# A change to a kernel

A Trainium2 kernel in Tile for eight cores. Each change is traced through the code before it is run; then its result is given, and at the end why.

## The inputs

From the reference program:

~~~python
kernel_name = 'mk_flamingo_gated_d1_seqx_r2_16b317'
~~~

The reference program's inputs, by name, type and shape, before any split over the cores:

~~~text
x: bfloat16 [16, 256, 1024]
ctx_1024: bfloat16 [16, 256, 512]
mask_Bx1x2048_ff1: bfloat16 [16, 1, 1024]
mask_Bx1x1024_ff1: bfloat16 [16, 1, 512]
g_xattn: bfloat16 [1]
g_ffn: bfloat16 [1]
L0_xattn_wq: bfloat16 [256, 256]
L0_xattn_bq: bfloat16 [256]
L0_xattn_wk: bfloat16 [256, 256]
L0_xattn_bk: bfloat16 [256]
L0_xattn_wv: bfloat16 [256, 256]
L0_xattn_bv: bfloat16 [256]
L0_xattn_wo: bfloat16 [256, 256]
L0_xattn_bo: bfloat16 [256]
L0_xattn_gamma: bfloat16 [256]
L0_xattn_beta: bfloat16 [256]
L0_ffn_w1: bfloat16 [1024, 1024]
L0_ffn_w3: bfloat16 [1024, 1024]
L0_ffn_w2: bfloat16 [1024, 1024]
L0_ffn_wr: bfloat16 [8, 1024]
~~~

## The kernel

This version passes the check below. Lines that stand in the diff are not repeated here, as marked.

~~~python
import numpy as np
import ml_dtypes
import concourse.bass as bass
import concourse.tile as tile
from concourse import mybir
from concourse.libnrt import CoreAddress, get_dma_mask_from_physical, logical_to_physical_core_id
AF = mybir.ActivationFunctionType
ALU = mybir.AluOpType
AX = mybir.AxisListType
BF = mybir.dt.bfloat16
F32 = mybir.dt.float32
ENG = mybir.EngineType
EPS = 1e-5
CORES = ("core_a", "core_b", "hbm")
def input_shard_spec():
    return {
        "x": (CORES, None, None),
        "ctx_1024": (CORES, None, None),
        "mask_Bx1x2048_ff1": (CORES, None, None),
        "mask_Bx1x1024_ff1": (CORES, None, None),
        "L0_ffn_w1": (CORES, None),
# ... lines 22 to 144 stand in the diff
        with tc.collective(
            replica_groups=[list(range(8))],
            shared_outs=[*[w[:] for w in wTb], recv[:], *[u[:] for u in urecv]],
# ... lines 148 to 332 stand in the diff
                    for c in range(2):
                        lo = 8 if (b == 0 and c == 0) else 0
# ... lines 335 to 338 stand in the diff
~~~

## The check

Each version is built for the chip and then run in the instruction-level simulator with its race detector on. The run must end, and the outputs must be finite and agree with the reference within bounds. A version can fail by a data race, a semaphore race, a deadlock, NaN or inf, wrong values, a read of memory that it has not written, or a refusal by the build. The simulator fills memory that was never written with NaN and refuses most reads of bytes that still belong to an earlier tile. Tile gives a tile its slot at its first write; tiles of one tag take their slots in the order in which the code first writes them, while other ready work may be reordered; a deadlock over slots is found when the kernel is built.

## Change 1, to the kernel above

~~~diff
--- before.py
+++ after.py
@@ -22,123 +22,236 @@
         "L0_ffn_w3": (CORES, None),
         "L0_ffn_w2": (CORES, None),
     }
+def _rank0_route(arm):
+    lg = arm.logical
+    base = lg - lg % 8
+    dst = logical_to_physical_core_id(base, arm.node_id_4)
+    mine = get_dma_mask_from_physical(int(arm) % 128, dst)
+    tot = sum(
+        bin(get_dma_mask_from_physical(logical_to_physical_core_id(base + q, arm.node_id_4), dst)).count("1")
+        for q in range(1, 8)
+    )
+    ca = CoreAddress.from_physical(dst)
+    return lg % 8, dict(pid=ca.pnc, routing_id=ca.rid, dma_engine_mask=mine), tot
 def kernel(tc, ins, outs):
     nc = tc.nc
     out = outs[0]
     x, ctx = ins["x"], ins["ctx_1024"]
     mask, mcond = ins["mask_Bx1x2048_ff1"], ins["mask_Bx1x1024_ff1"]
-    ident_np = np.eye(128, dtype=ml_dtypes.bfloat16)
-    cen = (np.eye(256) - 1.0 / 256).reshape(2, 128, 256).transpose(1, 0, 2)
-    cen_np = np.ascontiguousarray(cen).astype(ml_dtypes.bfloat16)
+    cen = (np.eye(256) - 1.0 / 256).reshape(2, 128, 256).transpose(1, 0, 2).reshape(128, 512)
+    c16_np = np.concatenate([np.eye(128), cen], 1).astype(ml_dtypes.bfloat16)
     bm = np.where((np.arange(128)[:, None] // 32) == (np.arange(128)[None, :] // 32), 0.0, -1e30)
-    bm_np = np.ascontiguousarray(np.stack([bm, bm], 1)).astype(np.float32)
-    iota_np = np.tile(np.arange(8, dtype=np.float32), (128, 1))
-    consts = dict(
-        ident=nc.inline_tensor(ident_np, name="c_ident"),
-        cen=nc.inline_tensor(cen_np, name="c_cen"),
-        bm=nc.inline_tensor(bm_np, name="c_bm"),
-        iota=nc.inline_tensor(iota_np, name="c_iota"),
-    )
+    c32_np = np.concatenate([bm, bm, np.tile(np.arange(8.0), (128, 1))], 1).astype(np.float32)
+    c16_d = nc.inline_tensor(c16_np, name="c16")
+    c32_d = nc.inline_tensor(c32_np, name="c32")
     with (
         tc.tile_pool(name="per", bufs=1) as P,
         tc.tile_pool(name="wk", bufs=2) as K,
-        tc.tile_pool(name="ps", bufs=8, space=bass.MemoryType.PSUM) as PS,
+        tc.tile_pool(name="psm", bufs=2, space=bass.MemoryType.PSUM) as PSM,
+        tc.tile_pool(name="psz", bufs=3, space=bass.MemoryType.PSUM) as PSZ,
+        tc.tile_pool(name="psh", bufs=3, space=bass.MemoryType.PSUM) as PSH,
     ):
-        def ps(shape, dt, name):
-            return PS.tile(shape, dt, name=name, tag="ps")
+        def pm(shape, dt, name):
+            return PSM.tile(shape, dt, name=name, tag="m")
+        def pz(shape, dt, name):
+            return PSZ.tile(shape, dt, name=name, tag="z")
+        def ph(shape, dt, name):
+            return PSH.tile(shape, dt, name=name, tag="h")
+        nc.scalar.preload_act_table_set("natural_log_exp_and_others")
         ctx_sb = P.tile([128, 2, 2, 512], BF, name="ctx_sb")
         x_sb = P.tile([128, 2, 2, 1024], BF, name="x_sb", tag="xh")
         wst = P.tile([128, 4, 2, 256], BF, name="wst")
         rows = P.tile([16, 128], BF, name="rows")
-        ident = P.tile([128, 128], BF, name="ident")
-        cen_sb = P.tile([128, 2, 256], BF, name="cen_sb")
-        bm_sb = P.tile([128, 2, 128], F32, name="bm_sb")
-        iota_sb = P.tile([128, 8], F32, name="iota_sb")
+        c16 = P.tile([128, 640], BF, name="c16")
+        c32 = P.tile([128, 264], F32, name="c32")
         qkb = P.tile([1, 512], BF, name="qkb")
         mask_bc = P.tile([128, 2, 1024], BF, name="mask_bc")
+        mrow = P.tile([16, 128], BF, name="mrow")
         g2 = P.tile([128, 2], BF, name="g2")
-        wnat = P.tile([128, 3, 1024], BF, name="wnat")
+        wnat = [P.tile([128, 1024], BF, name=f"wnat{i}") for i in range(3)]
         wr_nat = P.tile([8, 1024], BF, name="wr_nat")
-        for i, n in enumerate(("wq", "wk", "wo", "wv")):
-            e = nc.sync if i % 2 == 0 else nc.scalar
+        ident = c16[:, 0:128]
+        cen_sb = c16[:, 128:640].rearrange("p (c o) -> p c o", c=2)
+        bm_sb = c32[:, 0:256].rearrange("p (g e) -> p g e", g=2)
+        iota_sb = c32[:, 256:264]
+        def wload(e, i, n):
             e.dma_start(out=wst[:, i], in_=ins["L0_xattn_" + n][:].rearrange("(oc p) c -> p oc c", p=128))
-        nc.sync.dma_start(out=ctx_sb[:, 0], in_=ctx[0].rearrange("(cc p) t -> p cc t", p=128))
-        nc.sync.dma_start(out=ident[:], in_=consts["ident"][:, :])
-        nc.sync.dma_start(out=x_sb[:, 0], in_=x[0].rearrange("(cc p) t -> p cc t", p=128))
-        nc.sync.dma_start(out=qkb[0:1, 0:256], in_=ins["L0_xattn_bq"][:].unsqueeze(0))
-        nc.sync.dma_start(out=qkb[0:1, 256:512], in_=ins["L0_xattn_bk"][:].unsqueeze(0))
+        def bload(e, dst, src):
+            e.dma_start(out=dst, in_=src.rearrange("(cc p) t -> p cc t", p=128))
+        wload(nc.sync, 0, "wq")
+        wload(nc.scalar, 1, "wk")
+        bload(nc.sync, ctx_sb[:, 0], ctx[0])
+        nc.scalar.dma_start(out=c16[:], in_=c16_d[:, :])
+        nc.gpsimd.dma_start(out=qkb[0:1, 0:256], in_=ins["L0_xattn_bq"][:].unsqueeze(0))
+        nc.gpsimd.dma_start(out=qkb[0:1, 256:512], in_=ins["L0_xattn_bk"][:].unsqueeze(0))
+        nc.gpsimd.dma_start(out=rows[8:16, :], in_=mcond[:].rearrange("b o (j p) -> (b o j) p", p=128))
+        bload(nc.sync, x_sb[:, 0], x[0])
         for i, n in enumerate(("bv", "bo", "gamma", "beta")):
             nc.gpsimd.dma_start(out=rows[2 * i : 2 * i + 2, :], in_=ins["L0_xattn_" + n][:].rearrange("(a p) -> a p", p=128))
-        nc.gpsimd.dma_start(out=rows[8:16, :], in_=mcond[:].rearrange("b o (j p) -> (b o j) p", p=128))
+        nc.gpsimd.dma_start(out=mrow[:], in_=mask[:].rearrange("b o (j p) -> (b o j) p", p=128))
         nc.gpsimd.dma_start(out=g2[:, 0:1], in_=ins["g_xattn"][:].partition_broadcast(128))
         nc.gpsimd.dma_start(out=g2[:, 1:2], in_=ins["g_ffn"][:].partition_broadcast(128))
-        nc.sync.dma_start(out=cen_sb[:], in_=consts["cen"][:, :, :])
-        nc.sync.dma_start(out=bm_sb[:], in_=consts["bm"][:, :, :])
-        nc.sync.dma_start(out=wnat[:, 0], in_=ins["L0_ffn_w1"][:, :])
-        nc.sync.dma_start(out=ctx_sb[:, 1], in_=ctx[1].rearrange("(cc p) t -> p cc t", p=128))
-        nc.sync.dma_start(out=x_sb[:, 1], in_=x[1].rearrange("(cc p) t -> p cc t", p=128))
+        nc.sync.dma_start(out=wnat[0][:], in_=ins["L0_ffn_w1"][:, :])
+        wload(nc.sync, 2, "wo")
+        wload(nc.sync, 3, "wv")
+        bload(nc.sync, ctx_sb[:, 1], ctx[1])
+        nc.sync.dma_start(out=c32[:], in_=c32_d[:, :])
+        nc.sync.dma_start(out=wnat[1][:], in_=ins["L0_ffn_w3"][:, :])
+        bload(nc.sync, x_sb[:, 1], x[1])
         for b in range(2):
             nc.sync.dma_start(out=mask_bc[:, b], in_=mask[b, 0].partition_broadcast(128))
-        nc.sync.dma_start(out=wnat[:, 1], in_=ins["L0_ffn_w3"][:, :])
-        nc.sync.dma_start(out=wnat[:, 2], in_=ins["L0_ffn_w2"][:, :])
         nc.sync.dma_start(out=wr_nat[:], in_=ins["L0_ffn_wr"][:, :])
-        nc.sync.dma_start(out=iota_sb[:], in_=consts["iota"][:, :])
-        ones_bf = P.tile([128, 128], BF, name="ones_bf")
-        nc.vector.memset(ones_bf[:], 1.0 / 256)
+        nc.sync.dma_start(out=wnat[2][:], in_=ins["L0_ffn_w2"][:, :])
         one_row = P.tile([1, 128], BF, name="one_row")
         nc.vector.memset(one_row[:], 1.0)
         eps_t = P.tile([128, 1], F32, name="eps_t")
         nc.vector.memset(eps_t[:], EPS)
-        th = P.tile([128, 2], F32, name="th")
-        nc.scalar.activation(th[:], g2[:], AF.Tanh)
-        cols_ps = ps([128, 16], BF, "cols_ps")
-        nc.tensor.transpose(cols_ps[:], rows[:], ident[0:16, 0:16])
-        cols = P.tile([128, 16], BF, name="cols")
-        nc.vector.tensor_copy(cols[:], cols_ps[:])
-        mc = P.tile([128, 8], F32, name="mc")
-        nc.vector.tensor_copy(mc[:], cols_ps[:, 8:16])
-        thg = P.tile([128, 4], F32, name="thg")
-        nc.vector.tensor_scalar(thg[:], cols[:, 4:8], th[:, 0:1], None, ALU.mult)
         wst6 = P.tile([128, 8, 6], F32, name="wst6")
         wmv = P.tile([128, 8, 2], F32, name="wmv")
         wrs = P.tile([128, 8], F32, name="wrs")
         wn = P.tile([128, 4, 2, 256], BF, name="wn")
-        for i in range(4):
-            for oc in range(2):
-                nc.vector.bn_stats(wst6[:, 2 * i + oc], wst[:, i, oc])
-                nc.vector.bn_aggr(wmv[:, 2 * i + oc], wst6[:, 2 * i + oc])
-        nc.scalar.activation(wrs[:], wmv[:, :, 1], AF.Ln, bias=eps_t[:])
-        nc.scalar.activation(wrs[:], wrs[:], AF.Exp, scale=-0.5)
-        for i in range(4):
-            for oc in range(2):
-                k = 2 * i + oc
-                nc.vector.tensor_scalar(wn[:, i, oc], wst[:, i, oc], wmv[:, k, 0:1], wrs[:, k : k + 1], ALU.subtract, ALU.mult)
-        wqk_ps = ps([128, 2, 512], BF, "wqk_ps")
+        def wstd(lo):
+            for k in range(lo * 2, lo * 2 + 4):
+                nc.vector.bn_stats(wst6[:, k], wst[:, k // 2, k % 2])
+                nc.vector.bn_aggr(wmv[:, k], wst6[:, k])
+            ks = slice(lo * 2, lo * 2 + 4)
+            nc.scalar.activation(wrs[:, ks], wmv[:, ks, 1], AF.Ln, bias=eps_t[:])
+            nc.scalar.activation(wrs[:, ks], wrs[:, ks], AF.Exp, scale=-0.5)
+            for k in range(lo * 2, lo * 2 + 4):
+                nc.vector.tensor_scalar(wn[:, k // 2, k % 2], wst[:, k // 2, k % 2], wmv[:, k, 0:1], wrs[:, k : k + 1], ALU.subtract, ALU.mult)
+        wqkT = P.tile([128, 2, 512], BF, name="wqkT")
+        woT = P.tile([128, 2, 256], BF, name="woT")
+        wstd(0)
+        wqk_ps = pz([128, 2, 512], BF, "wqk_ps")
         for i in range(2):
             for oc in range(2):
                 for cc in range(2):
-                    nc.tensor.transpose(wqk_ps[:, cc, i * 256 + oc * 128 : i * 256 + oc * 128 + 128], wn[:, i, oc, cc * 128 : cc * 128 + 128], ident[:])
-        wqkT = P.tile([128, 2, 512], BF, name="wqkT")
+                    nc.tensor.transpose(wqk_ps[:, cc, i * 256 + oc * 128 : i * 256 + oc * 128 + 128], wn[:, i, oc, cc * 128 : cc * 128 + 128], ident)
         nc.vector.tensor_copy(wqkT[:], wqk_ps[:])
-        woc_ps = ps([128, 2, 256], F32, "woc_ps")
-        for dc in range(2):
-            for oc in range(2):
-                nc.tensor.matmul(woc_ps[:, dc], lhsT=wn[:, 2, oc, dc * 128 : dc * 128 + 128], rhs=cen_sb[:, oc], start=(oc == 0), stop=(oc == 1))
-        woT = P.tile([128, 2, 256], BF, name="woT")
-        nc.scalar.copy(woT[:], woc_ps[:])
+        cols_ps = pm([128, 32], BF, "cols_ps")
+        nc.tensor.transpose(cols_ps[:, 0:16], rows[:], ident[0:16, 0:16])
+        nc.tensor.transpose(cols_ps[:, 16:32], mrow[:], ident[0:16, 0:16])
+        cols = P.tile([128, 16], BF, name="cols")
+        nc.vector.tensor_copy(cols[:], cols_ps[:, 0:16])
+        mc = P.tile([128, 24], F32, name="mc")
+        nc.vector.tensor_copy(mc[:], cols_ps[:, 8:32])
+        def qk_stage(b):
+            qk = K.tile([128, 4, 512], BF, name="qk", tag="qk")
+            for j in range(4):
+                q_ps = pm([128, 512], F32, "q_ps")
+                for c in range(2):
+                    nc.tensor.matmul(q_ps[:], lhsT=ctx_sb[:, b, c, j * 128 : j * 128 + 128], rhs=wqkT[:, c], start=(c == 0), stop=False)
+                nc.tensor.matmul(q_ps[:], lhsT=one_row[:], rhs=qkb[:], start=False, stop=True)
+                nc.scalar.activation(qk[:, j], q_ps[:], AF.Copy, scale=mc[:, b * 4 + j : b * 4 + j + 1])
+            return qk
+        def sm_stage(qk):
+            s_ps = pm([128, 2, 128], F32, "s_ps")
+            for g in range(2):
+                for j in range(4):
+                    nc.tensor.matmul(s_ps[:, g], lhsT=qk[:, j, g * 128 : g * 128 + 128], rhs=qk[:, j, 256 + g * 128 : 256 + g * 128 + 128], start=(j == 0), stop=(j == 3))
+            sm = K.tile([128, 2, 128], F32, name="sm", tag="sm", bufs=3)
+            nc.vector.tensor_tensor(sm[:], s_ps[:], bm_sb, ALU.add)
+            mx = K.tile([128, 2], F32, name="mx")
+            nc.vector.reduce_max(mx[:], sm[:], axis=AX.X)
+            nc.vector.tensor_scalar(mx[:], mx[:], -1.0 / 90.0, None, ALU.mult)
+            pe = K.tile([128, 2, 128], F32, name="pe", tag="sm", bufs=3)
+            se = K.tile([128, 2], F32, name="se")
+            for g in range(2):
+                nc.scalar.activation(pe[:, g], sm[:, g], AF.Exp, bias=mx[:, g : g + 1], scale=1.0 / 90.0, accum_out=se[:, g : g + 1])
+            nc.vector.reciprocal(se[:], se[:])
+            pb = K.tile([128, 2, 128], BF, name="pb")
+            for g in range(2):
+                nc.vector.tensor_scalar(pb[:, g], pe[:, g], se[:, g : g + 1], None, ALU.mult)
+            return pb
+        def xn_stage(b):
+            xs6 = K.tile([128, 2, 2, 6], F32, name="xs6")
+            xmv = K.tile([128, 2, 2], F32, name="xmv")
+            for c in range(2):
+                for h in range(2):
+                    nc.vector.bn_stats(xs6[:, c, h], x_sb[:, b, c, h * 512 : h * 512 + 512])
+                nc.vector.bn_aggr(xmv[:, c], xs6[:, c])
+            xr = K.tile([128, 2], F32, name="xr")
+            nc.scalar.activation(xr[:], xmv[:, :, 1], AF.Ln, bias=eps_t[:])
+            nc.scalar.activation(xr[:], xr[:], AF.Exp, scale=-0.5)
+            xn = K.tile([128, 2, 1024], BF, name="xn", tag="xn")
+            for c in range(2):
+                nc.vector.tensor_scalar(xn[:, c], x_sb[:, b, c], xmv[:, c, 0:1], xr[:, c : c + 1], ALU.subtract, ALU.mult)
+            return xn
+        def xb_stage(b):
+            xb = K.tile([128, 2, 1024], BF, name="xb", tag="xb")
+            for o in range(2):
+                nc.gpsimd.tensor_scalar(xb[:, o], mask_bc[:, b], thg[:, 2 + o : 3 + o], None, ALU.mult)
+                nc.gpsimd.tensor_tensor(xb[:, o], xb[:, o], x_sb[:, b, o], ALU.add)
+            return xb
+        def m_stage(pb):
+            a_ps = pm([128, 2, 256], F32, "a_ps")
+            for g in range(2):
+                nc.tensor.matmul(a_ps[:, g], lhsT=pb[:, g], rhs=woT[:, g], start=True, stop=True)
+            at = K.tile([128, 2, 256], BF, name="at")
+            nc.vector.tensor_copy(at[:], a_ps[:])
+            m_ps = pm([128, 2, 256], F32, "m_ps")
+            for c in range(2):
+                for g in range(2):
+                    nc.tensor.matmul(m_ps[:, c], lhsT=wn[:, 3, g, c * 128 : c * 128 + 128], rhs=at[:, g], start=(g == 0), stop=False)
+                nc.tensor.matmul(m_ps[:, c], lhsT=ident, rhs=cen_sb[:, c], start=False, stop=True)
+            mt = K.tile([128, 2, 256], BF, name="mt")
+            nc.scalar.copy(mt[:], m_ps[:])
+            b_ps = pm([1, 256], F32, "b_ps")
+            for g in range(2):
+                nc.tensor.matmul(b_ps[:], lhsT=cols[:, g : g + 1], rhs=at[:, g], start=(g == 0), stop=False)
+            for g in range(2):
+                nc.tensor.matmul(b_ps[:], lhsT=cols[:, 2 + g : 3 + g], rhs=cen_sb[:, g], start=False, stop=(g == 1))
+            brow = K.tile([1, 2, 256], BF, name="brow")
+            for q in range(2):
+                nc.vector.tensor_copy(brow[:, q], b_ps[:])
+            return mt, brow
+        def z_stage(b, mt, brow, xn):
+            yT = K.tile([128, 8, 256], BF, name="yT")
+            for jj in range(4):
+                z_ps = pz([128, 2, 256], F32, "z_ps")
+                nc.tensor.matmul(z_ps[:], lhsT=one_row[:], rhs=brow[:], start=True, stop=False)
+                for q in range(2):
+                    j = 2 * jj + q
+                    for c in range(2):
+                        nc.tensor.matmul(z_ps[:, q], lhsT=xn[:, c, j * 128 : j * 128 + 128], rhs=mt[:, c], start=False, stop=(q == 1 and c == 1))
+                z6 = K.tile([128, 2, 6], F32, name="z6")
+                zmv = K.tile([128, 2, 2], F32, name="zmv")
+                for q in range(2):
+                    nc.vector.bn_stats(z6[:, q], z_ps[:, q])
+                    nc.vector.bn_aggr(zmv[:, q], z6[:, q])
+                zr = K.tile([128, 2], F32, name="zr")
+                nc.scalar.activation(zr[:], zmv[:, :, 1], AF.Ln, bias=eps_t[:])
+                nc.scalar.activation(zr[:], zr[:], AF.Exp, scale=-0.5)
+                nc.vector.tensor_tensor(zr[:], zr[:], mc[:, 8 + b * 8 + 2 * jj : 10 + b * 8 + 2 * jj], ALU.mult)
+                for q in range(2):
+                    nc.scalar.activation(yT[:, 2 * jj + q], z_ps[:, q], AF.Copy, scale=zr[:, q : q + 1])
+            return yT
+        x1 = P.tile([128, 2, 2, 1024], BF, name="x1")
+        xT = P.tile([128, 8, 512], BF, name="xT")
+        def x1_stage(b, yT, xb):
+            xsum = K.tile([128, 2], F32, name="xsum")
+            xm2 = K.tile([128, 2], F32, name="xm2")
+            junk = K.tile([128, 1024], BF, name="junk", bufs=1)
+            for o in range(2):
+                y_ps = pz([128, 8, 128], BF, "y_ps")
+                for j in range(8):
+                    nc.tensor.transpose(y_ps[:, j], yT[:, j, o * 128 : o * 128 + 128], ident)
+                nc.vector.scalar_tensor_tensor(x1[:, b, o], y_ps[:].rearrange("p j t -> p (j t)"), thg[:, o : o + 1], xb[:, o], ALU.mult, ALU.add, accum_out=xsum[:, o : o + 1])
+                nc.vector.tensor_scalar(xsum[:, o : o + 1], xsum[:, o : o + 1], -1.0 / 1024, None, ALU.mult)
+                nc.scalar.activation(junk[:], x1[:, b, o], AF.Square, bias=xsum[:, o : o + 1], accum_out=xm2[:, o : o + 1])
+            yr = K.tile([128, 2], F32, name="yr")
+            nc.scalar.activation(yr[:], xm2[:], AF.Ln, bias=eps_t[:], scale=1.0 / 1024)
+            nc.scalar.activation(yr[:], yr[:], AF.Exp, scale=-0.5)
+            xn2 = K.tile([128, 2, 1024], BF, name="xn2", tag="xn")
+            for c in range(2):
+                nc.vector.tensor_scalar(xn2[:, c], x1[:, b, c], xsum[:, c : c + 1], yr[:, c : c + 1], ALU.add, ALU.mult)
+                xt_ps = pm([128, 8, 128], BF, "xt_ps")
+                for k in range(8):
+                    nc.tensor.transpose(xt_ps[:, k], xn2[:, c, k * 128 : k * 128 + 128], ident)
+                e = nc.vector.tensor_copy if c == 0 else nc.scalar.copy
+                e(xT[:, :, b * 256 + c * 128 : b * 256 + c * 128 + 128], xt_ps[:])
         wTs = [P.tile([128, 8, 128], BF, name=f"wTs{i}") for i in range(3)]
         wTb = [P.tile([128, 8, 8, 128], BF, name=f"wTb{i}") for i in range(3)]
-        for i in range(3):
-            t_ps = ps([128, 8, 128], BF, "t_ps")
-            for k in range(8):
-                nc.tensor.transpose(t_ps[:, k], wnat[:, i, k * 128 : k * 128 + 128], ident[:])
-            nc.any.tensor_copy(wTs[i][:], t_ps[:])
-        wr_ps = ps([128, 8, 8], BF, "wr_ps")
-        for k in range(8):
-            nc.tensor.transpose(wr_ps[:, k], wr_nat[:, k * 128 : k * 128 + 128], ident[0:8, 0:8])
-        wrT = P.tile([128, 8, 8], BF, name="wrT")
-        nc.vector.tensor_copy(wrT[:], wr_ps[:])
-        x1 = P.tile([128, 2, 2, 1024], BF, name="x1")
         recv = P.tile([128, 7, 2, 2, 1024], BF, name="recv")
         usend = P.tile([128, 2, 32], F32, name="usend")
         urecv = [P.tile([128, 8, 32], F32, name=f"urecv{h}") for h in range(2)]
@@ -148,185 +261,135 @@
             sems=7,
         ) as cc_:
             s_w, s_x, s_u = cc_.sems[0:3], cc_.sems[3:5], cc_.sems[5:7]
-            for i in range(3):
+            def w_bcast(i, e):
+                t_ps = ph([128, 8, 128], BF, "t_ps")
+                for k in range(8):
+                    nc.tensor.transpose(t_ps[:, k], wnat[i][:, k * 128 : k * 128 + 128], ident)
+                e(wTs[i][:], t_ps[:])
                 inc = cc_.remote_dma_broadcast_einops(wTb[i][:], wTs[i][:], remote_sem=s_w[i], repeat="R p k d -> S p R k d")
                 cc_.wait_inc(s_w[i], inc, acquire=[wTb[i][:]])
-            xT = P.tile([128, 8, 512], BF, name="xT")
-            for b in range(2):
-                qk = K.tile([128, 4, 512], BF, name="qk", tag="qk")
-                for j in range(4):
-                    q_ps = ps([128, 512], F32, "q_ps")
-                    for c in range(2):
-                        nc.tensor.matmul(q_ps[:], lhsT=ctx_sb[:, b, c, j * 128 : j * 128 + 128], rhs=wqkT[:, c], start=(c == 0), stop=False)
-                    nc.tensor.matmul(q_ps[:], lhsT=one_row[:], rhs=qkb[:], start=False, stop=True)
-                    nc.scalar.activation(qk[:, j], q_ps[:], AF.Copy, scale=mc[:, b * 4 + j : b * 4 + j + 1])
-                s_ps = ps([128, 2, 128], F32, "s_ps")
-                for g in range(2):
-                    for j in range(4):
-                        nc.tensor.matmul(s_ps[:, g], lhsT=qk[:, j, g * 128 : g * 128 + 128], rhs=qk[:, j, 256 + g * 128 : 256 + g * 128 + 128], start=(j == 0), stop=(j == 3))
-                sm = K.tile([128, 2, 128], F32, name="sm", tag="sm", bufs=3)
-                nc.vector.tensor_tensor(sm[:], s_ps[:], bm_sb[:], ALU.add)
-                mx = K.tile([128, 2], F32, name="mx")
-                nc.vector.reduce_max(mx[:], sm[:], axis=AX.X)
-                nc.vector.tensor_scalar(mx[:], mx[:], -1.0 / 90.0, None, ALU.mult)
-                pe = K.tile([128, 2, 128], F32, name="pe", tag="sm", bufs=3)
-                se = K.tile([128, 2], F32, name="se")
-                for g in range(2):
-                    nc.scalar.activation(pe[:, g], sm[:, g], AF.Exp, bias=mx[:, g : g + 1], scale=1.0 / 90.0, accum_out=se[:, g : g + 1])
-                nc.vector.reciprocal(se[:], se[:])
-                pb = K.tile([128, 2, 128], BF, name="pb")
-                for g in range(2):
-                    nc.vector.tensor_scalar(pb[:, g], pe[:, g], se[:, g : g + 1], None, ALU.mult)
-                a_ps = ps([128, 2, 256], F32, "a_ps")
-                for g in range(2):
-                    nc.tensor.matmul(a_ps[:, g], lhsT=pb[:, g], rhs=woT[:, g], start=True, stop=True)
-                at = K.tile([128, 2, 256], BF, name="at")
-                nc.vector.tensor_copy(at[:], a_ps[:])
-                xs6 = K.tile([128, 2, 2, 6], F32, name="xs6")
-                xmv = K.tile([128, 2, 2], F32, name="xmv")
-                for c in range(2):
-                    for h in range(2):
-                        nc.vector.bn_stats(xs6[:, c, h], x_sb[:, b, c, h * 512 : h * 512 + 512])
-                    nc.vector.bn_aggr(xmv[:, c], xs6[:, c])
-                xr = K.tile([128, 2], F32, name="xr")
-                nc.scalar.activation(xr[:], xmv[:, :, 1], AF.Ln, bias=eps_t[:])
-                nc.scalar.activation(xr[:], xr[:], AF.Exp, scale=-0.5)
-                mhi = K.tile([128, 2], BF, name="mhi")
-                mlo = K.tile([128, 2], BF, name="mlo")
-                nc.vector.tensor_scalar(mhi[:], xmv[:, :, 0], -1.0, None, ALU.mult)
-                nc.vector.scalar_tensor_tensor(mlo[:], xmv[:, :, 0], -1.0, mhi[:], ALU.mult, ALU.subtract)
-                m_ps = ps([128, 2, 256], F32, "m_ps")
-                for c in range(2):
-                    for g in range(2):
-                        nc.tensor.matmul(m_ps[:, c], lhsT=wn[:, 3, g, c * 128 : c * 128 + 128], rhs=at[:, g], start=(g == 0), stop=False)
-                    nc.tensor.matmul(m_ps[:, c], lhsT=ident[:], rhs=cen_sb[:, c], start=False, stop=True)
-                mt = K.tile([128, 2, 256], BF, name="mt")
-                for c in range(2):
-                    nc.scalar.activation(mt[:, c], m_ps[:, c], AF.Copy, scale=xr[:, c : c + 1])
-                b_ps = ps([128, 2], F32, "b_ps")
-                for o in range(2):
-                    osl = slice(o * 128, o * 128 + 128)
-                    mm = []
-                    for c in range(2):
-                        mm += [(at[:, c, osl], cols[:, c : c + 1]), (cen_sb[:, c, osl], cols[:, 2 + c : 3 + c]),
-                               (mt[:, c, osl], mhi[:, c : c + 1]), (mt[:, c, osl], mlo[:, c : c + 1])]
-                    for i, (l, r) in enumerate(mm):
-                        nc.tensor.matmul(b_ps[:, o : o + 1], lhsT=l, rhs=r, start=(i == 0), stop=(i == len(mm) - 1))
-                bias = K.tile([128, 2], F32, name="bias")
-                nc.vector.tensor_copy(bias[:], b_ps[:])
-                xb = K.tile([128, 2, 1024], BF, name="xb", tag="xb")
-                for o in range(2):
-                    nc.vector.scalar_tensor_tensor(xb[:, o], mask_bc[:, b], thg[:, 2 + o : 3 + o], x_sb[:, b, o], ALU.mult, ALU.add)
-                for h in range(2):
-                    hs = slice(h * 512, h * 512 + 512)
-                    z = []
-                    v_ps = ps([128, 512], F32, "v_ps")
-                    for o in range(2):
-                        z_ps = ps([128, 512], F32, f"z_ps{o}")
-                        for c in range(2):
-                            nc.tensor.matmul(z_ps[:], lhsT=mt[:, c, o * 128 : o * 128 + 128], rhs=x_sb[:, b, c, hs], start=(c == 0), stop=(c == 1))
-                        sq = K.tile([128, 512], BF, name=f"sq{o}", tag="sq", bufs=3)
-                        nc.scalar.activation(sq[:], z_ps[:], AF.Square, bias=bias[:, o : o + 1])
-                        nc.tensor.matmul(v_ps[:], lhsT=ones_bf[:], rhs=sq[:], start=(o == 0), stop=(o == 1))
-                        z.append(z_ps)
-                    rs = K.tile([128, 512], F32, name="rs")
-                    nc.scalar.activation(rs[:], v_ps[:], AF.Ln, bias=eps_t[:])
-                    nc.scalar.activation(rs[:], rs[:], AF.Exp, scale=-0.5)
-                    nc.gpsimd.tensor_tensor(rs[:], rs[:], mask_bc[:, b, hs], ALU.mult)
-                    for o in range(2):
-                        y = K.tile([128, 512], F32, name=f"y{o}", tag="y")
-                        nc.vector.scalar_tensor_tensor(y[:], z[o][:], bias[:, o : o + 1], rs[:], ALU.add, ALU.mult)
-                        nc.vector.scalar_tensor_tensor(x1[:, b, o, hs], y[:], thg[:, o : o + 1], xb[:, o, hs], ALU.mult, ALU.add)
-                ys6 = K.tile([128, 2, 2, 6], F32, name="ys6")
-                ymv = K.tile([128, 2, 2], F32, name="ymv")
-                for c in range(2):
-                    for h in range(2):
-                        nc.vector.bn_stats(ys6[:, c, h], x1[:, b, c, h * 512 : h * 512 + 512])
-                    nc.vector.bn_aggr(ymv[:, c], ys6[:, c])
-                yr = K.tile([128, 2], F32, name="yr")
-                nc.scalar.activation(yr[:], ymv[:, :, 1], AF.Ln, bias=eps_t[:])
-                nc.scalar.activation(yr[:], yr[:], AF.Exp, scale=-0.5)
-                xn2 = K.tile([128, 2, 1024], BF, name="xn2", tag="qk")
-                for c in range(2):
-                    nc.vector.tensor_scalar(xn2[:, c], x1[:, b, c], ymv[:, c, 0:1], yr[:, c : c + 1], ALU.subtract, ALU.mult)
-                    xt_ps = ps([128, 8, 128], BF, "xt_ps")
-                    for k in range(8):
-                        nc.tensor.transpose(xt_ps[:, k], xn2[:, c, k * 128 : k * 128 + 128], ident[:])
-                    nc.vector.tensor_copy(xT[:, :, b * 256 + c * 128 : b * 256 + c * 128 + 128], xt_ps[:])
+            def send_x1(b):
                 for arm in tc.SwitchCoreId([ENG.Pool], n=128):
-                    lg = arm.logical
-                    r = lg % 8
-                    dst = logical_to_physical_core_id(lg - r, arm.node_id_4)
-                    me = int(arm) % 128
-                    ca = CoreAddress.from_physical(dst)
-                    msk = get_dma_mask_from_physical(me, dst)
+                    r, route, tot = _rank0_route(arm)
                     if r == 0:
-                        tot = sum(
-                            bin(get_dma_mask_from_physical(logical_to_physical_core_id(lg + q, arm.node_id_4), dst)).count("1")
-                            for q in range(1, 8)
-                        )
                         cc_.wait_inc(s_x[b], tot, acquire=[recv[:, :, b]])
                     else:
-                        cc_.remote_dma(recv[:, r - 1, b], x1[:, b], remote_sem=s_x[b], pid=ca.pnc, routing_id=ca.rid, dma_engine_mask=msk)
-            lg_ps = ps([128, 4, 8], F32, "lg_ps")
-            for t in range(4):
-                for k in range(8):
-                    nc.tensor.matmul(lg_ps[:, t], lhsT=xT[:, k, t * 128 : t * 128 + 128], rhs=wrT[:, k], start=(k == 0), stop=(k == 7))
-            lgs = P.tile([128, 4, 8], F32, name="lgs")
-            nc.vector.tensor_copy(lgs[:], lg_ps[:])
-            mx8 = P.tile([128, 4, 8], F32, name="mx8")
-            ix8 = P.tile([128, 4, 8], mybir.dt.uint32, name="ix8")
-            for t in range(4):
-                nc.vector.max(mx8[:, t], lgs[:, t])
-                nc.vector.max_index(ix8[:, t], mx8[:, t], lgs[:, t])
-            ixf = P.tile([128, 4, 2], F32, name="ixf")
-            nc.vector.tensor_copy(ixf[:], ix8[:, :, 0:2])
-            gd = P.tile([128, 4], F32, name="gd")
-            nc.vector.tensor_tensor(gd[:], mx8[:, :, 0], mx8[:, :, 1], ALU.subtract)
-            gt = P.tile([128, 4], F32, name="gt")
-            nc.scalar.activation(gt[:], gd[:], AF.Tanh, scale=0.5)
-            gg = P.tile([128, 2, 4], F32, name="gg")
-            nc.vector.tensor_scalar(gg[:, 0], gt[:], 0.5, 0.5, ALU.mult, ALU.add)
-            nc.vector.tensor_scalar(gg[:, 1], gt[:], -0.5, 0.5, ALU.mult, ALU.add)
-            oh = P.tile([128, 2, 4, 8], F32, name="oh")
+                        cc_.remote_dma(recv[:, r - 1, b], x1[:, b], remote_sem=s_x[b], **route)
+            w_bcast(0, nc.scalar.copy)
+            qk0 = qk_stage(0)
+            th = P.tile([128, 2], F32, name="th")
+            nc.vector.tensor_scalar(th[:], g2[:], 2.0, 60.0, ALU.mult, ALU.min)
+            nc.scalar.activation(th[:], th[:], AF.Exp)
+            nc.vector.tensor_scalar(th[:], th[:], 1.0, None, ALU.add)
+            nc.vector.reciprocal(th[:], th[:])
+            nc.vector.tensor_scalar(th[:], th[:], -2.0, 1.0, ALU.mult, ALU.add)
+            thg = P.tile([128, 4], F32, name="thg")
+            nc.vector.tensor_scalar(thg[:], cols[:, 4:8], th[:, 0:1], None, ALU.mult)
+            wstd(2)
+            woc_ps = pz([128, 2, 256], F32, "woc_ps")
+            for dc in range(2):
+                for oc in range(2):
+                    nc.tensor.matmul(woc_ps[:, dc], lhsT=wn[:, 2, oc, dc * 128 : dc * 128 + 128], rhs=cen_sb[:, oc], start=(oc == 0), stop=(oc == 1))
+            nc.scalar.copy(woT[:], woc_ps[:])
+            pb0 = sm_stage(qk0)
+            xn0 = xn_stage(0)
+            mt0, brow0 = m_stage(pb0)
+            w_bcast(1, nc.vector.tensor_copy)
+            xb0 = xb_stage(0)
+            yT0 = z_stage(0, mt0, brow0, xn0)
+            qk1 = qk_stage(1)
+            pb1 = sm_stage(qk1)
+            x1_stage(0, yT0, xb0)
+            send_x1(0)
+            xn1 = xn_stage(1)
+            mt1, brow1 = m_stage(pb1)
+            xb1 = xb_stage(1)
+            wr_ps = pm([128, 8, 8], BF, "wr_ps")
+            for k in range(8):
+                nc.tensor.transpose(wr_ps[:, k], wr_nat[:, k * 128 : k * 128 + 128], ident[0:8, 0:8])
+            wrT = P.tile([128, 8, 8], BF, name="wrT")
+            nc.vector.tensor_copy(wrT[:], wr_ps[:])
+            yT1 = z_stage(1, mt1, brow1, xn1)
+            x1_stage(1, yT1, xb1)
+            w_bcast(2, nc.vector.tensor_copy)
+            send_x1(1)
+            h1 = [K.tile([128, 8, 256], BF, name=f"h1_{b}", tag="xb") for b in range(2)]
+            h2 = P.tile([128, 4, 1024], BF, name="h2", tag="xh")
             G = P.tile([128, 4, 8], BF, name="G")
-            for t in range(4):
-                for q in range(2):
-                    nc.vector.tensor_scalar(oh[:, q, t], iota_sb[:], ixf[:, t, q : q + 1], gg[:, q, t : t + 1], ALU.is_equal, ALU.mult)
-            nc.vector.tensor_tensor(G[:], oh[:, 0], oh[:, 1], ALU.add)
-            h1 = [K.tile([128, 4, 512], BF, name=f"h1_{i}", tag="xb") for i in range(2)]
-            for m in range(8):
-                h_ps = ps([128, 512], F32, "h_ps")
-                for k in range(8):
-                    nc.tensor.matmul(h_ps[:], lhsT=wTb[0][:, m, k], rhs=xT[:, k], start=(k == 0), stop=(k == 7))
-                nc.scalar.activation(h1[m // 4][:, m % 4], h_ps[:], AF.Silu)
-            h2 = P.tile([128, 4, 1024], BF, name="h2", tag="xh")
-            for half in range(2):
-                for t in range(4):
-                    h_ps = ps([128, 4, 128], F32, "h_ps")
+            def gate(b):
+                lg_ps = pm([128, 2, 8], F32, "lg_ps")
+                for t in range(2):
                     for k in range(8):
-                        nc.tensor.matmul(h_ps[:], lhsT=h1[k // 4][:, k % 4, t * 128 : t * 128 + 128], rhs=wTb[1][:, half * 4 : half * 4 + 4, k], start=(k == 0), stop=(k == 7))
-                    nc.scalar.activation(h2[:, t, half * 512 : half * 512 + 512], h_ps[:], AF.Silu)
-                u_ps = ps([128, 4, 8], F32, "u_ps")
+                        nc.tensor.matmul(lg_ps[:, t], lhsT=xT[:, k, b * 256 + t * 128 : b * 256 + t * 128 + 128], rhs=wrT[:, k], start=(k == 0), stop=(k == 7))
+                lgs = K.tile([128, 2, 8], F32, name="lgs")
+                nc.vector.tensor_copy(lgs[:], lg_ps[:])
+                mx8 = K.tile([128, 2, 8], F32, name="mx8")
+                ix8 = K.tile([128, 2, 8], mybir.dt.uint32, name="ix8")
+                for t in range(2):
+                    nc.vector.max(mx8[:, t], lgs[:, t])
+                    nc.vector.max_index(ix8[:, t], mx8[:, t], lgs[:, t])
+                ixf = K.tile([128, 2, 2], F32, name="ixf")
+                nc.vector.tensor_copy(ixf[:], ix8[:, :, 0:2])
+                gt = K.tile([128, 2], F32, name="gt")
+                nc.vector.tensor_tensor(gt[:], mx8[:, :, 0], mx8[:, :, 1], ALU.subtract)
+                nc.scalar.activation(gt[:], gt[:], AF.Tanh, scale=0.5)
+                gg = K.tile([128, 2, 2], F32, name="gg")
+                nc.vector.tensor_scalar(gg[:, 0], gt[:], 0.5, 0.5, ALU.mult, ALU.add)
+                nc.vector.tensor_scalar(gg[:, 1], gt[:], -0.5, 0.5, ALU.mult, ALU.add)
+                oh = K.tile([128, 2, 2, 8], F32, name="oh")
+                for t in range(2):
+                    for q in range(2):
+                        nc.vector.tensor_scalar(oh[:, q, t], iota_sb, ixf[:, t, q : q + 1], gg[:, q, t : t + 1], ALU.is_equal, ALU.mult)
+                nc.vector.tensor_tensor(G[:, 2 * b : 2 * b + 2], oh[:, 0], oh[:, 1], ALU.add)
+            def gemm1(b):
+                for mm in range(4):
+                    h_ps = ph([128, 2, 256], F32, "h_ps")
+                    for q in range(2):
+                        for k in range(8):
+                            nc.tensor.matmul(h_ps[:, q], lhsT=wTb[0][:, 2 * mm + q, k], rhs=xT[:, k, b * 256 : b * 256 + 256], start=(k == 0), stop=(k == 7))
+                    nc.scalar.activation(h1[b][:, 2 * mm : 2 * mm + 2], h_ps[:], AF.Silu)
+            def gemm2(b, half):
+                for t in range(2):
+                    h_ps = ph([128, 4, 128], F32, "h_ps")
+                    for k in range(8):
+                        nc.tensor.matmul(h_ps[:], lhsT=h1[b][:, k, t * 128 : t * 128 + 128], rhs=wTb[1][:, half * 4 : half * 4 + 4, k], start=(k == 0), stop=(k == 7))
+                    nc.scalar.activation(h2[:, 2 * b + t, half * 512 : half * 512 + 512], h_ps[:], AF.Silu)
+            def u_stage(half):
+                u_ps = pm([128, 4, 8], F32, "u_ps")
                 for kk in range(4):
                     for t in range(4):
                         nc.tensor.matmul(u_ps[:, kk], lhsT=h2[:, t, half * 512 + kk * 128 : half * 512 + kk * 128 + 128], rhs=G[:, t], start=(t == 0), stop=(t == 3))
                 nc.vector.tensor_copy(usend[:, half], u_ps[:].rearrange("p k e -> p (k e)"))
                 inc = cc_.remote_dma_broadcast_einops(urecv[half][:], usend[:, half], remote_sem=s_u[half], repeat="R p k -> S p R k")
                 cc_.wait_inc(s_u[half], inc, acquire=[urecv[half][:]])
-        ub = P.tile([128, 2, 32], BF, name="ub")
-        uf = P.tile([128, 2, 32], F32, name="uf")
-        f_ps = [ps([8, 4, 128], F32, f"f_ps{d}") for d in range(2)]
-        for half in range(2):
-            nc.vector.reduce_sum(uf[:, half], urecv[half][:].rearrange("p r k -> p k r"), axis=AX.X)
-            nc.vector.tensor_copy(ub[:, half], uf[:, half])
-            for d in range(2):
+            ub = P.tile([128, 2, 32], BF, name="ub")
+            f_ps = pz([128, 256], F32, "f_ps")
+            def f_stage(half):
+                with nc.allow_low_precision("bf16 operand of the last matmul"):
+                    nc.vector.reduce_sum(ub[:, half], urecv[half][:].rearrange("p r k -> p k r"), axis=AX.X)
                 for kk in range(4):
                     k = half * 4 + kk
-                    nc.tensor.matmul(f_ps[d][:], lhsT=ub[:, half, kk * 8 : kk * 8 + 8], rhs=wTb[2][:, d * 4 : d * 4 + 4, k], start=(k == 0), stop=(k == 7))
-        fin = P.tile([8, 1024], BF, name="fin")
-        for d in range(2):
-            nc.vector.scalar_tensor_tensor(fin[:, d * 512 : d * 512 + 512], f_ps[d][:].rearrange("p a b -> p (a b)"), th[0:8, 1:2], x1[0:8, 0, 0, d * 512 : d * 512 + 512], ALU.mult, ALU.add)
+                    for j in range(4):
+                        nc.tensor.matmul(f_ps[32 * j : 32 * j + 8, :], lhsT=ub[:, half, kk * 8 : kk * 8 + 8], rhs=wTb[2][:, 2 * j : 2 * j + 2, k], start=(k == 0), stop=(k == 7), tile_position=(0, 32 * j))
+            x1r = P.tile([128, 256], BF, name="x1r")
+            for j in range(4):
+                nc.sync.dma_start(out=x1r[32 * j : 32 * j + 8, :], in_=x1[0:8, 0, 0, 256 * j : 256 * j + 256])
+            gate(0)
+            gemm1(0)
+            gemm2(0, 0)
+            gemm2(0, 1)
+            gate(1)
+            gemm1(1)
+            gemm2(1, 0)
+            u_stage(0)
+            gemm2(1, 1)
+            f_stage(0)
+            u_stage(1)
+        f_stage(1)
+        fin = P.tile([128, 256], BF, name="fin")
+        for j in range(4):
+            sl = slice(32 * j, 32 * j + 8)
+            nc.vector.scalar_tensor_tensor(fin[sl], f_ps[sl], th[sl, 1:2], x1r[sl], ALU.mult, ALU.add)
         for arm in tc.SwitchCoreId([ENG.SP], n=128):
             if arm.logical % 8 == 0:
                 for b in range(2):
@@ -335,4 +398,5 @@
                         nc.sync.dma_start(out=out[b, c * 128 + lo : c * 128 + 128, :], in_=x1[lo:128, b, c])
                     for r in range(1, 8):
                         nc.sync.dma_start(out=out[2 * r + b].rearrange("(c p) t -> p c t", p=128), in_=recv[:, r - 1, b])
-                nc.sync.dma_start(out=out[0, 0:8, :], in_=fin[:])
+                for j in range(4):
+                    nc.sync.dma_start(out=out[0, 0:8, 256 * j : 256 * j + 256], in_=fin[32 * j : 32 * j + 8, :])
~~~

### Trace

1. Hunks in order.
 - Hunk 1 adds `_rank0_route`. It packs constants into `c16` [128,640] BF and `c32` [128,264] F32. It splits PSUM into `psm`/`psz`/`psh` with 2/3/3 bufs and reorders the loads. It adds `mrow`, splits `wnat`, adds helper stages `qk_stage` to `x1_stage`, and moves `x1` and `xT` up.
 - Hunk 2 puts the broadcasts in `w_bcast`, derives tanh from Exp, calls the stages interleaved, splits gate, gemm1 and gemm2 by batch, and moves `f_stage(0)` into the collective. It adds `x1r`, column-tiled `f_ps` and `fin` [128,256].
 - Hunk 3 stores `fin` in four pieces.

2. PSUM size. Do the three pools fit eight banks? `wqk_ps` is 2*512*2 = 2048 B, `z_ps` 2*256*4 = 2048 B, `y_ps` and `xt_ps` 8*128*2 = 2048 B, and `h_ps` 2048 B. Every tile is at most one bank, and 2+3+3 = 8. It fits exactly.

3. Slot order in PSUM. Tag m is first written as cols, q×4, s, a, m, b, q×4, s, xt×2, a, m, b, wr, xt×2, lg, u and so on. Each tile's reader stands before the write two places later: `at` copies `a_ps` before `m_ps` is written, and `b_ps` takes `a_ps`'s slot after that copy. Tag z runs wqk, woc, z×4, y×2, z×4, y×2, f; only `f_ps` lives long, and it is last. Tag h holds `t_ps`×3 and then `h_ps`. No cycle appears.

4. SBUF rotation. Tag xn is written as xn0, xn2(0), xn1, xn2(1). With 2 slots, xn1 takes xn0's slot after `z_stage(0)`, and xn2(1) takes xn2(0)'s after its transposes. Tag xb is xb0, xb1, h1_0, h1_1; xb0 is last read in `x1_stage(0)`. `h2` takes the slot of `x_sb`, whose last readers are `xn_stage(1)` and `xb_stage(1)`, both earlier. No circular wait.

5. Names. `thg` is used inside `xb_stage`, but `thg = P.tile(...)` runs before `xb0 = xb_stage(0)`. `G`, `h1`, `h2`, `wrT` and `f_ps` are all bound before their callers run.

6. Masks. `cols_ps[:, 0:16]` holds `rows`, and 16:32 holds `mrow`. `mc` copies 8:32, so mc[0:8] is the condition mask and mc[8:24] the mask from `mrow`. For b=1, jj=3 the slice is 22:24, the last two columns. It agrees.

7. Values of z. The old code folds `xr` into `mt` and the mean into the bias. The new `xn` = (x − mean)·xr, with `mt` unscaled and `brow` = bvᵀ·at + boᵀ·cen. These are equal. `z_ps` starts with one full-bank matmul with `start=True`, setting all 512 columns, and the others use `start=False`; by the Trainium skill's PSUM page they accumulate. No second start clears the bank. The columns are centred by `cen`, so scaling by `zr` without subtracting the mean matches the old ones/256 variance. Bf16 rounding of `brow` and `yT` is small.

8. x1. `y_ps[:, j]` is [o,t], flattened to 1024. The update is y·gamma·th + (mask·beta·th + x), as before. `xsum` becomes −mean, and Square with that bias gives 1024·var in `xm2`. `xn2` adds `xsum`, which is the right sign. The Pool operands in `xb_stage` are all SBUF, so they are legal.

9. Tanh: 1 − 2/(1+exp(2g)), clipped at exponent 60. It is finite on both sides.

10. Collective order. Pool meets bcast0, wait0, bcast1, wait1, send_x1(0), bcast2, wait2, send_x1(1), u0, u1. Rank 0 blocks in send_x1(0) on sends that the other ranks issue before bcast2. Every rank runs the same order, so there is no cross-core cycle. `s_w`, `s_x` and `s_u` are each used once per index.

11. f. For j=3 the output is partitions 96:104, tile (0,96), with M=8. The four groups lie in four quadrants of one bank, and each start clears only its own quadrant. `f_stage(0)` reads `urecv[0]` and `wTb[2]` after their acquiring waits. The output is [8,256] against a moving operand [128,2,128]: 256 columns each, though of different rank. Whether the builder compares rank is not stated; the older activation into a 512-wide slice from [128,4,128] is a different instruction and closes nothing. In the last op, `f_ps[sl]`, `th[sl]` and `x1r[sl]` all start at 32j.

12. SBUF space. The new double-buffered tiles are large: `xn` (its own tag), `yT`, `brow`, `junk`. The old file held `sq`, `rs` and `y`. Persistent bytes per partition:
 - ctx 4096, xh 8192, wst 4096, rows 256, c16 1280, c32 1056, qkb 1024, mask_bc 4096, mrow 256, g2 32: 24384.
 - wnat 6144, wr_nat 2048, one_row 256, eps 32, wst6/wmv/wrs 288, wn 4096, wqkT 2048, woT 1024, cols and mc 128: 16064, running total 40448.
 - x1 8192, xT 8192, wTs 6144, wTb 49152, recv 57344, usend 256, urecv 2048: 131328, total 171776.
 - th, thg 64, wrT 128, G 64, ub 128, x1r 512, fin 512: 1408, total 173184.

13. Pool `wk`, 2 slots unless marked:
 - qk 8192, sm 3×1024 = 3072, mx and se 128, pb 1024, xs6/xmv/xr 320, xn 8192, xb 8192: 29120.
 - at 2048, mt 2048, brow 2048, yT 8192, z6/zmv/zr 256: 14592, total 43712.
 - xsum/xm2/yr 192, junk 2048, gate tiles about 830: total about 46780.
 
 The sum is 173184 + 46780 ≈ 219960 B, or 214.8 KiB.

14. Against which limit? The Trainium skill's SBUF page gives 224 KiB active less 16 KiB of DMA-descriptor scratch, about 208 KiB = 212992 B. The new total is over by about 7 KB. The old file on the same count: persistent about 175000 (fin 2048, ones_bf 256, gate tiles in `per`). Its `wk` is qk 8192, sm 3072, xb 8192, sq 3072, rs 4096, y 4096, at and mt 4096, pb 1024 and small ones, about 36800. That gives about 211800 B, just below the limit. So the count agrees with the version that builds, and the change adds about 8 KB with about 1 KB free. Both pools stay open together, so no reuse between them recovers it.

15. Weighing. Slots, sums, semaphores and values close. The space total exceeds the usable partition on every schedule, and it is met at the build. The mixed-rank matmul in `f_stage` would, if refused, be the same kind of failure. The remaining doubt is whether the scratch is really withheld here. The forecast is a refusal by the build for lack of SBUF.

Verdict before the run: the build refuses it (chance of passing: 30 in 100).

### Result

The version was refused by the build.

~~~text
ValueError: Not enough space for pool "wk" with 45.6875 kb per partition, max_allocated=0 in MemoryType.SB. There was 38.71875 kb per partition left
Pool allocated at kernel.py:58
~~~

## Trying a fix

Steps 12 to 14 found this fault: `wk` asks 45.6875 kb and 38.71875 are left, 7136 B short. A repair must overlay dead bytes: `wTs` on the already transposed `wnat` saves 6144 B, and normalising `wst` in place of a separate `wn` saves 4096 B.

~~~diff
--- before.py
+++ after.py
@@ -69,5 +69,5 @@
         mrow = P.tile([16, 128], BF, name="mrow")
         g2 = P.tile([128, 2], BF, name="g2")
-        wnat = [P.tile([128, 1024], BF, name=f"wnat{i}") for i in range(3)]
+        wnat = [P.tile([128, 1024], BF, name=f"wnat{i}", tag=f"ffw{i}") for i in range(3)]
         wr_nat = P.tile([8, 1024], BF, name="wr_nat")
         ident = c16[:, 0:128]
@@ -110,5 +110,5 @@
         wmv = P.tile([128, 8, 2], F32, name="wmv")
         wrs = P.tile([128, 8], F32, name="wrs")
-        wn = P.tile([128, 4, 2, 256], BF, name="wn")
+        wn = wst
         def wstd(lo):
             for k in range(lo * 2, lo * 2 + 4):
@@ -251,5 +251,5 @@
                 e = nc.vector.tensor_copy if c == 0 else nc.scalar.copy
                 e(xT[:, :, b * 256 + c * 128 : b * 256 + c * 128 + 128], xt_ps[:])
-        wTs = [P.tile([128, 8, 128], BF, name=f"wTs{i}") for i in range(3)]
+        wTs = [P.tile([128, 8, 128], BF, name=f"wTs{i}", tag=f"ffw{i}") for i in range(3)]
         wTb = [P.tile([128, 8, 8, 128], BF, name=f"wTb{i}") for i in range(3)]
         recv = P.tile([128, 7, 2, 2, 1024], BF, name="recv")
~~~

The two overlays free 10240 B against 7136 B missing, leaving 3104 B. Each `wTs[i]` is first written from `t_ps`, after the last reads of `wnat[i]`, so its slot wait adds no cycle. The in-place `tensor_scalar` writes each element where it reads it, after `bn_stats`. The remaining risk is a fault that the space error hid, such as a race or wrong values in the new column-tiled output, since this version has never been simulated. Chance of passing: 72 in 100.

The patched version passed the check.

The run confirms that the 10240 B freed cover the shortage, and that slots, values and orderings hold in the simulator; the patched version was not run on a chip. The patch cures the fault for the check and keeps every stage of the change. It gives up only the raw `wst` and separate buffers for `wTs`. Neither overlay was tested alone; by the count neither is enough alone, since 6144 B and 4096 B are each less than 7136 B. Nor must a repair overlay dead bytes, as the try says: by the same count `bufs=1` for `yT` and for the tag `xn` would free 8192 B, but that was not run. `junk` placed in the slot of a dead `wst` would save 2048 B instead of the in-place 4096 B.

## Why change 1 failed

Tiles of one tag share its slots, and the bytes of different tags add up. In a pool with `bufs=2` each new tag whose tile names no `bufs` of its own therefore costs twice its size, against what the persistent pool `per` leaves of the partition.

`yT` and `xn` have tags of their own here, 8192 B each over two slots. `brow` and `junk` add 2048 B each, and the dropped `sq`, `rs` and `y` give back only 11264 B. Before the change no `yT` or separate `xn` existed and `xn2` shared `tag="qk"`, so `wk` came to about 36800 B and fitted.

On a chip. The build refuses this version, so no program exists and nothing reaches a chip.

The trace in hindsight. Steps 12 to 14 decided it. Step 12 is false where it lists `junk` among the double-buffered tiles: `junk` is declared with `bufs=1`, and step 13 rightly counts it once, at 2048 B. Step 3's "lg, u and so on" leaves out a second `lg_ps`: `gate(1)` stands before `u_stage(0)`, so the order is lg, lg, u, u, and the slots still close.

Step 10 is false at "Pool meets bcast0, wait0, bcast1, wait1" and "Rank 0 blocks in send_x1(0)". `cc_.wait_inc` as written here executes nothing and holds no engine; later accesses to the buffers in `acquire=` wait. Its conclusion of no cycle did not need those waits.

The result settles the scratch doubt: 173184 + 39648 = 212832 B, within 160 B of the 212992 B assumed. Step 11's open question on the mixed-rank matmul in `f_stage` is settled by the patched version, which keeps those lines and passes.

To carry over. When a change adds or enlarges tiles, tags or slots in any pool, add up each tag's largest tile times its slots over all the pools open together, and compare the sum with the usable bytes of a partition. The kernel before had only about 1 KiB free.
